# A change to a kernel

A Trainium2 kernel in raw Bass. Each change is traced through the code before it is run; then its result is given, and at the end why.

## The inputs

The reference program's inputs, by name, type and shape:

~~~text
x: float32 [128, 128, 128]
adj: float32 [128, 128, 128]
nodemask: float32 [128, 128]
L0_gnn_W1: float32 [5, 128, 256]
L0_gnn_b1: float32 [5, 256]
L0_gnn_W2: float32 [5, 256, 128]
L0_gnn_b2: float32 [5, 128]
L0_gnn_fusion_w: float32 [5]
L0_ffn_Wg: float32 [8, 128]
L0_ffn_bg: float32 [8]
L0_ffn_W1: float32 [8, 512, 128]
L0_ffn_b1: float32 [8, 512]
L0_ffn_W2: float32 [8, 128, 512]
L0_ffn_b2: float32 [8, 128]
L1_gnn_W: float32 [128, 128]
L1_gnn_b: float32 [128]
L1_ffn_sW1: float32 [128, 128]
L1_ffn_sb1: float32 [128]
L1_ffn_sW2: float32 [128, 128]
L1_ffn_sb2: float32 [128]
L1_ffn_sW3: float32 [128, 128]
L1_ffn_sb3: float32 [128]
L1_ffn_eW1: float32 [4, 128, 128]
L1_ffn_eb1: float32 [4, 128]
L1_ffn_eW2: float32 [4, 128, 64]
L1_ffn_eb2: float32 [4, 64]
L1_ffn_eW3: float32 [4, 64, 128]
L1_ffn_eb3: float32 [4, 128]
L1_ffn_gW: float32 [128, 4]
L1_ffn_gb: float32 [4]
~~~

## The kernel

This version passes the check below. Parts that the changes do not touch are left out, as marked.

~~~python
import numpy as np
import concourse.bass as bass
from concourse import mybir
from contextlib import ExitStack
F32 = mybir.dt.float32
F16 = mybir.dt.float16
F32R = mybir.dt.float32r
I32 = mybir.dt.int32
ALU = mybir.AluOpType
ACT = mybir.ActivationFunctionType
AX = mybir.AxisListType
P = 128
B = 128
N = P
D = P
R = 4
W = R * P
# ... lines 18 to 28 left out
HC = H0 // P
# ... lines 30 to 36 left out
E1 = 4
# ... lines 38 to 40 left out
def consts():
# ... lines 42 to 47 left out
    before = (i[:, None] < i[None, :]).astype(np.float32)
# ... lines 49 to 53 left out
        np.broadcast_to(np.arange(P, dtype=np.float32), (P, P)),
# ... lines 55 to 59 left out
        np.broadcast_to(np.arange(P, dtype=np.float32), (P, P)),
        np.broadcast_to(np.arange(NCOL, dtype=np.float32), (P, NCOL)),
    ], axis=1).astype(np.float16)
    selp = np.zeros((2 * R * E1, R, 2, P), np.float32)
    for k in range(R):
        for e in range(E1):
            selp[k * E1 + e::R * E1, k, e // 2, (e % 2) * 64:(e % 2) * 64 + 64] = 1
# ... lines 67 to 71 left out
def build(nc, x_tok, x_grp, a_grp, w_grp, fus, wg, bg, w_exp, a_t, w_gcn, b_gcn, mask_t,
          w_s, b_s, e_w1, e_w2, e_w3, b_e, b_out, gw, gb, cf_d, ch_d, sel_d, selp_d, out):
    xln_d = nc.dram_tensor("xln_scratch", (B * N, D), F32, kind="Internal").ap()
    y_d = nc.dram_tensor("expert_rows_scratch", (NTP * TILE, D), F32, kind="Internal").ap()
    c_d = [nc.dram_tensor(f"group_rows_scratch{g}", (GB[g] * R * GPT[g] * GN[g], D), F32, kind="Internal").ap()
           for g in range(len(GROUPS))]
    top = ExitStack()
    with top:
        def alloc(ctx, name, shape, dt=F32):
            return ctx.enter_context(nc.sbuf_tensor(name, shape, dt))
        def bank(ctx, name, shape, dt=F32):
            return ctx.enter_context(nc.psum_tensor(name, shape, dt))
        def sem(name):
            return top.enter_context(nc.semaphore(name))
# ... lines 86 to 122 left out
        with ExitStack() as ctx:
# ... lines 124 to 143 left out
            yt = alloc(ctx, "yt", [P, W])
            ht = alloc(ctx, "ht", [P, 2, W])
# ... lines 146 to 151 left out
            p_t = bank(ctx, "p_t", [P, R, D])
            p_h = [bank(ctx, f"p_h{c}", [P, W]) for c in range(2)]
# ... lines 154 to 176 left out
            h_done = sem("g_h_done")
# ... lines 178 to 185 left out
            with nc.Block() as block:
                @block.sync
                def _(sp):
# ... lines 189 to 194 left out
                    def store(j):
                        g, b = batch_of[j]
                        rows = GPT[g] * GN[g]
                        dst = c_d[g][b * R * rows:(b + 1) * R * rows, :].rearrange("(k r) d -> r k d", r=rows)
                        sp.wait_ge(orl_ready, j + 1)
                        sp.dma_start(dst, orl[j % 2][0:rows, :, :]).then_inc(stored[j % 2], 16)
# ... lines 201 to 242 left out
                def _(act):
# ... lines 244 to 247 left out
                    def body(i, p, first, middle, back):
                        j = i + p
                        q = 1 - p
                        if middle:
                            act.wait_ge(t_done, j)
                            nc.scalar.activation(yt[:, :], p_t[:, :, :].rearrange("p r d -> p (r d)"), ACT.Copy)\
                              .then_inc(yt_ready, 1)
                            for c in range(2):
                                act.wait_ge(h_done, 2 * j + c - 1)
                                nc.scalar.activation(ht[:, c, :], p_h[c][:, :], ACT.Relu,
# ... lines 258 to 265 left out
                def _(pe):
                    def body(i, p, first, middle, back):
# ... lines 268 to 289 left out
                        if middle:
                            pe.wait_ge(ys_ready, j)
                            for k in range(R):
                                last = nc.tensor.transpose(p_t[:, k, :], ys[:, k, :], ident)
# ... lines 294 to 302 left out
                        if middle:
                            pe.wait_ge(w_loaded[q], 8 * i + 16 if p else 8 * i)
                            pe.wait_ge(yt_ready, j)
                            for c in range(2):
                                nc.tensor.matmul(p_h[c][:, :], wj[q][:, c * P:(c + 1) * P], yt[:, :],
                                                 start=True, stop=True).then_inc(h_done, 1)
# ... lines 309 to 312 left out
                def _(dve):
# ... lines 314 to 317 left out
                    nc.vector.tensor_scalar(fe[:, :], fw[:, :], fm[:, 0:1], None, ALU.subtract).then_inc(fus_s, 1)
# ... lines 319 to 331 left out
                    def body(i, p, first, middle, back):
# ... lines 333 to 374 left out
                        if first:
# ... lines 376 to 383 left out
                            for k in range(R):
                                last = nc.vector.tensor_scalar(xs[p][:, k, :], xg[p][:, k, :], mv[p][:, k, 0:1],
                                                               dsc[p][:, k:k + 1], ALU.subtract, ALU.mult)
# ... lines 387 to 400 left out
        with ExitStack() as ctx:
# ... lines 402 to 413 left out
            xt = alloc(ctx, "gxt", [P, 2, W])
            p_sel = [bank(ctx, f"p_sel{p}", [P, RG, D]) for p in range(2)]
            p_t = [bank(ctx, f"p_gt{h}", [P, R, D]) for h in range(2)]
# ... lines 417 to 432 left out
            with nc.Block() as block:
# ... lines 434 to 471 left out
                def _(act):
                    def body(i, p, first, second, third, last_):
                        j = i + p
                        if third:
# ... lines 476 to 485 left out
                            for h in range(2):
                                act.wait_ge(t_done, 2 * j - 3 + h)
                                nc.scalar.activation(xt[:, h, :], p_t[h][:, :, :].rearrange("p r d -> p (r d)"),
                                                     ACT.Copy).then_inc(xt_ready, 1)
                    turns4(act, NB, body)
                @block.tensor
                def _(pe):
                    def body(i, p, first, second, third, last_):
# ... lines 494 to 512 left out
                        if third:
                            for h in range(2):
                                pe.wait_ge(xl_ready, 2 * j - 3 + h)
                                for k in range(R):
                                    last = nc.tensor.transpose(p_t[h][:, k, :], xl[p][:, h * R + k, :], ident)
# ... lines 518 to 558 left out
        with ExitStack() as ctx:
# ... lines 560 to 610 left out
            with nc.Block() as block:
# ... lines 612 to 619 left out
                def _(act):
                    iota = ch[:, CH_I:CH_I + P].unsqueeze(2).to_broadcast([P, P, TB])
                    nc.scalar.activation(iota_l[:, :, :], iota, ACT.Copy).then_inc(iota_set, 1)
                    iota = ch[:, CH_H:CH_H + NCOL].unsqueeze(2).to_broadcast([P, NCOL, TB])
                    nc.scalar.activation(iota_c[:, :, :], iota, ACT.Copy).then_inc(iota_set, 1)
                    act.wait_ge(dif_ready, 1)
                    nc.scalar.activation(dif[:, :], dif[:, :], ACT.Exp).then_inc(exp_done, 1)
                    def times_node(m, p):
                        act.wait_ge(hot_s, m + 1)
                        for k in range(2):
                            last = nc.scalar.activation(lp[p][k][:, :, :], hot[k][:, :, :], ACT.Copy,
# ... lines 631 to 672 left out
                def _(dve):
# ... lines 674 to 679 left out
                    flat = lambda t: t[:, :, :].rearrange("p b e -> p (b e)")
                    src = lg
                    for k in range(2):
# ... lines 683 to 690 left out
                        if k == 0:
                            step(nc.vector.scalar_tensor_tensor(flat(lg), flat(mask[0]), BIG, flat(lg),
# ... lines 693 to 695 left out
                    nc.vector.tensor_tensor(dif[:, :], top_s[1][:, :], top_s[0][:, :], ALU.subtract)\
# ... lines 697 to 773 left out
        ws = alloc(top, "ws", [P, 3 * P])
        bs = alloc(top, "bs", [P, 2])
        w1 = alloc(top, "w1", [P, E1, P])
        w2 = alloc(top, "w2", [P, E1, P // 2])
        w3 = alloc(top, "w3", [P, 2, D])
        be = alloc(top, "be", [P, E1 + 2])
        vraw = alloc(top, "vraw", [KV, R, D])
        gws = alloc(top, "gws", [P, E1])
        gbs = alloc(top, "gbs", [P, E1])
        selraw = alloc(top, "selraw", [2 * R * E1, R, 2, P])
        c_loaded = sem("l_consts_loaded")
        NC = 13
        with ExitStack() as ctx:
# ... lines 787 to 790 left out
            xh = [alloc(ctx, f"exh{p}", [P, W], F32R) for p in range(2)]
            xl = [alloc(ctx, f"exl{p}", [P, W], F32R) for p in range(2)]
            hr = [alloc(ctx, f"ehr{k}", [P, W]) for k in range(2)]
            hh = alloc(ctx, "ehh", [P, HC, W], F32R)
            hl = alloc(ctx, "ehl", [P, HC, W], F32R)
            yt = [alloc(ctx, f"eyt{p}", [P, W]) for p in range(2)]
# ... lines 797 to 799 left out
            p_h = [bank(ctx, f"p_eh{c}", [P, W]) for c in range(HC)]
            p_y = [bank(ctx, f"p_ey{p}", [P, W]) for p in range(2)]
# ... lines 802 to 811 left out
            h_done = sem("e_h_done")
# ... lines 813 to 821 left out
            with nc.Block() as block:
                @block.sync
                def _(sp):
                    for dst, src in ((wgcn[:, :], w_gcn), (bgcn[:, :], b_gcn), (maskt[:, :], mask_t),
                                     (ws[:, :], w_s), (bs[:, :], b_s), (w1[:, :, :], e_w1), (w2[:, :, :], e_w2),
                                     (w3[:, :, :], e_w3), (be[:, :], b_e), (vraw[:, :, :], b_out),
                                     (gws[:, :], gw), (gbs[:, :], gb), (selraw[:, :, :, :], selp_d)):
                        sp.dma_start(dst, src).then_inc(c_loaded, 16)
                    dst = y_d.rearrange("(t p) d -> p t d", p=P)
                    with sp.Fori(0, NTP - 1, 2) as i:
                        for p in range(2):
                            sp.wait_ge(yo_ready, i + p + 1)
                            sp.dma_start(dst[:, bass.ds((i + p) * R, R), :], yo[p][:, :, :]).then_inc(stored[p], 16)
# ... lines 835 to 855 left out
                def _(act):
                    def evacuate(j, p):
                        act.wait_ge(x_done, j + 1)
                        nc.scalar.activation(xh[p][:, :], p_x[:, :, :].rearrange("p r d -> p (r d)"), ACT.Copy)\
                          .then_inc(xh_ready, 1)
                    def hidden(j, p, c):
                        act.wait_ge(h_done, HC * j + c + 1)
                        act.wait_ge(hl_ready, HC * j + c + 1)
                        nc.scalar.activation(hr[c % 2][:, :], p_h[c][:, :], ACT.Relu, bias=bc[p][:, c:c + 1])\
                          .then_inc(hr_ready, 1)
                        act.wait_ge(hr_ready, HC * j + c + 1)
                        nc.scalar.activation(hh[:, c, :], hr[c % 2][:, :], ACT.Copy).then_inc(hh_ready, 1)
                    def turned(j, i, p):
                        act.wait_ge(yo_done, j + 1)
                        act.wait_ge(stored[p], 8 * i + 1)
                        nc.scalar.activation(yo[p][:, :, :], p_yo[:, :, :], ACT.Copy).then_inc(yo_ready, 1)
# ... lines 872 to 891 left out
                def _(pe):
# ... lines 893 to 897 left out
                    def parts(dst, w_hi, w_lo, a_hi, a_lo, start, stop):
                        nc.tensor.matmul(dst, w_hi, a_hi, start=start, stop=False)
                        nc.tensor.matmul(dst, w_hi, a_lo, start=False, stop=False)
                        return nc.tensor.matmul(dst, w_lo, a_hi, start=False, stop=stop)
                    def up(j, p, c):
                        parts(p_h[c][:, :], wh[p][:, cols1(c)], wl[p][:, cols1(c)], xh[p][:, :], xl[p][:, :],
                              True, True).then_inc(h_done, 1)
# ... lines 905 to 917 left out
                    def turn(i, p, after, before):
# ... lines 919 to 922 left out
                        up(j, p, 0)
                        if before:
                            down(j - 1, q, 2)
                        up(j, p, 1)
# ... lines 927 to 936 left out
                        up(j, p, 2)
# ... lines 938 to 941 left out
                        up(j, p, 3)
# ... lines 943 to 949 left out
                    turn(NTP - 2, 0, True, True)
                    turn(NTP - 2, 1, False, True)
                    down(NTP - 1, 1, 2)
                    down(NTP - 1, 1, 3)
                    transpose_y(NTP - 1, 1)
                @block.vector
                def _(dve):
                    dve.sem_inc(stored[0], 1)
                    dve.sem_inc(stored[1], 1)
                    dve.sem_inc(hl_ready, 2)
                    def take(j, p, w, half, ready):
                        cols = slice(half * H0, (half + 1) * H0)
                        nc.vector.tensor_copy(wh[p][:, cols], w[:, cols]).then_inc(wh_ready, 1)
                        dve.wait_ge(wh_ready, 2 * j + half + 1)
                        nc.vector.tensor_tensor(wl[p][:, cols], w[:, cols], wh[p][:, cols].bitcast(F32),
                                                ALU.subtract).then_inc(ready, 1)
                    def of_tile(j):
                        e = dve.value_load(texp[0:1, bass.ds(j, 1)], min_val=0, max_val=E0 - 1)
                        return wall[:, bass.ds(e, 1), :].rearrange("p a w -> p (a w)")
                    def take_1(j, p, w):
                        nc.vector.tensor_copy(bc[p][:, :], w[:, WW:EW])
                        take(j, p, w, 0, w1_ready)
                    def x_lo(j, p):
                        dve.wait_ge(xh_ready, j + 1)
                        nc.vector.tensor_tensor(xl[p][:, :], p_x[:, :, :].rearrange("p r d -> p (r d)"),
                                                xh[p][:, :].bitcast(F32), ALU.subtract).then_inc(xl_ready, 1)
                    def h_lo(j, c):
                        dve.wait_ge(hh_ready, HC * j + c + 1)
                        nc.vector.tensor_tensor(hl[:, c, :], hr[c % 2][:, :], hh[:, c, :].bitcast(F32), ALU.subtract)\
                          .then_inc(hl_ready, 1)
                    def rows(j, p):
                        dve.wait_ge(y_done, j + 1)
                        nc.vector.tensor_scalar(yt[p][:, :], p_y[p][:, :], bc[p][:, HC:HC + 1], None,
                                                ALU.add).then_inc(yt_ready, 1)
                    def turn(i, p, after, before):
                        j = i + p
                        q = 1 - p
                        if after and before:
                            w = of_tile(j + 1)
                        h_lo(j, 0)
                        if before:
                            rows(j - 1, q)
                        if after and before:
                            dve.wait_ge(yt_ready, j)
                            take_1(j + 1, q, w)
                        h_lo(j, 1)
                        if after:
                            x_lo(j + 1, q)
                        h_lo(j, 2)
                        if after and before:
                            take(j + 1, q, w, 1, w2_ready)
                        h_lo(j, 3)
                    for t in range(2):
                        w = of_tile(t)
                        take_1(t, t, w)
                        take(t, t, w, 1, w2_ready)
                    x_lo(0, 0)
                    turn(0, 0, True, False)
                    turn(0, 1, True, True)
                    with dve.Fori(2, NTP - 3, 2) as i:
                        turn(i, 0, True, True)
                        turn(i, 1, True, True)
                    turn(NTP - 2, 0, True, True)
                    turn(NTP - 2, 1, False, True)
                    rows(NTP - 1, 1)
        with ExitStack() as ctx:
            NB = B // R
            vout = alloc(ctx, "vout", [KV, R, D], F32R)
            selp = alloc(ctx, "selp", [2 * R * E1, R, 2, P], F32R)
            ones = alloc(ctx, "ones_l", [P, 1])
            at = [alloc(ctx, f"at{p}", [P, R, P]) for p in range(2)]
            yg = [alloc(ctx, f"yg{p}", [P, 2, R, D]) for p in range(2)]
            idx = [alloc(ctx, f"idx{p}", [P, 2, R], I32) for p in range(2)]
            st = [alloc(ctx, f"st_l{k}", [P, R, 6]) for k in range(2)]
            mv = [alloc(ctx, f"mv_l{k}", [P, R, 2]) for k in range(2)]
            pre = [alloc(ctx, f"pre_l{k}", [P, 2 * R]) for k in range(2)]
            root = [alloc(ctx, f"root_l{k}", [P, 2 * R]) for k in range(2)]
            rd = alloc(ctx, "rd", [P, R])
            nb = [alloc(ctx, f"nb{k}", [P, R]) for k in range(2)]
            dm = alloc(ctx, "dm", [P, R])
# ... lines 1030 to 1035 stand in the diff
            he = [alloc(ctx, f"he{e}", [P, W]) for e in range(E1)]
            rp = [alloc(ctx, f"rp{k}", [P, W]) for k in range(2)]
            rc = [alloc(ctx, f"rc{k}", [P, W]) for k in range(2)]
            cw = alloc(ctx, "cw", [P, R, E1])
            cws = alloc(ctx, "cws", [P, P // (R * E1), R, E1], F32R)
            cwt = alloc(ctx, "cwt", [KV, P], F32R)
            outx = [alloc(ctx, f"outx{p}", [P, R, D]) for p in range(2)]
            sm = [alloc(ctx, f"sm{k}", [P, R, E1]) for k in range(6)]
            sv = [alloc(ctx, f"sv{k}", [P, R]) for k in range(8)]
            p_h = [bank(ctx, f"p_lh{k}", [P, W]) for k in range(2)]
            p_t = bank(ctx, "p_lt", [P, R, D])
            p_hl = bank(ctx, "p_hl", [P, R, D])
            p_ag = bank(ctx, "p_ag", [P, R, D])
            p_sm = bank(ctx, "p_sm", [P, 512])
            p_cb = bank(ctx, "p_cb", [P, R, D])
            p_out = bank(ctx, "p_out", [P, R, D])
            LG, CT = 16, P
            flat = lambda t: t[:, :, :].rearrange("p r d -> p (r d)")
            set_ = sem("l_set")
            v_s = sem("l_v_s")
            cw_s = sem("l_cw_s")
            a_loaded = pair("l_a_loaded")
            gathered = pair("l_gathered")
            idx_ready = sem("l_idx_ready")
            a_ready = sem("l_a_ready")
            x2_ready = sem("l_x2_ready")
            deg_done = sem("l_deg_done")
            pre_ready = [sem(f"l_pre_ready{k}") for k in range(2)]
            root_done = [sem(f"l_root_done{k}") for k in range(2)]
            nb_ready = [sem(f"l_nb_ready{k}") for k in range(2)]
            ln = [sem(f"l_norm_steps{k}") for k in range(2)]
            x3_ready = sem("l_x3_ready")
            rd_ready = sem("l_rd_ready")
            weigh = sem("l_weigh_steps")
            sx = sem("l_router_steps")
            xn_ready = [sem(f"l_xn_ready{k}") for k in range(2)]
# ... lines 1072 to 1077 stand in the diff
            gr_ready = sem("l_gr_ready")
            lg_done = sem("l_lg_done")
            d_ready = sem("l_d_ready")
            exp_done = sem("l_exp_done")
            cw_ready = sem("l_cw_ready")
            ct_done = sem("l_ct_done")
            cwt_ready = sem("l_cwt_ready")
            cb_done = sem("l_cb_done")
            h_done = sem("l_h_done")
            h_ready = sem("l_h_ready")
            rc_ready = sem("l_rc_ready")
            out_done = sem("l_out_done")
            out_ready = sem("l_out_ready")
            stored = pair("l_stored")
            SX = 17
            with nc.Block() as block:
                @block.sync
                def _(sp):
                    def load(j, p):
                        sp.dma_start(at[p][:, :, :], a_t[:, bass.ds(R * j, R), :]).then_inc(a_loaded[p], 16)
                    def store(j, p):
                        sp.wait_ge(out_ready, j + 2)
                        sp.dma_start(out.rearrange("b n d -> n b d")[:, bass.ds(R * j, R), :], outx[p][:, :, :])\
                          .then_inc(stored[p], 16)
                    load(0, 0)
                    load(1, 1)
                    sp.wait_ge(ag_done, 1)
                    load(2, 0)
                    with sp.Fori(0, NB - 5, 2) as i:
                        for p in range(2):
                            sp.wait_ge(ag_done, i + p + 2)
                            load(i + p + 3, 1 - p)
                            store(i + p, p)
                    sp.wait_ge(ag_done, NB - 2)
                    load(NB - 1, 1)
                    for j in range(NB - 4, NB):
                        store(j, j % 2)
                    for p in range(2):
                        sp.wait_ge(stored[p], 8 * NB + 1)
                @block.gpsimd
                def _(pool):
                    def gather(j, p):
                        nc.gpsimd.tensor_copy(idx[p][:, :, :], pos_i[:, :, bass.ds(R * j, R)]).then_inc(idx_ready, 1)
                        pool.wait_ge(idx_ready, j + 1)
                        pool.sem_inc(passed, 1)
                        for c in range(2):
                            for k in range(R):
                                pool.indirect_dma_start(
                                    out=yg[p][:, c, k, :], out_offset=None, in_=y_d,
                                    in_offset=bass.IndirectOffsetOnAxis(ap=idx[p][:, c, k:k + 1], axis=0))\
                                    .then_inc(gathered[p], 16)
                    def plus_one(j, p, n):
                        pool.wait_ge(a_loaded[p], n)
                        nc.gpsimd.tensor_tensor(at[p][:, :, :], at[p][:, :, :],
                                                ident.unsqueeze(1).to_broadcast([P, R, P]), ALU.add)\
                          .then_inc(a_ready, 1)
                    def roots(n, k):
                        pool.wait_ge(pre_ready[k], n)
                        w = (2 - k) * R
                        nc.gpsimd.tensor_tensor(root[k][:, 0:w], pre[k][:, 0:w], mhalf[:, 0:w], ALU.pow)\
                          .then_inc(root_done[k], 1)
                    gather(0, 0)
                    plus_one(0, 0, 16)
                    gather(1, 1)
                    plus_one(1, 1, 16)
                    roots(1, 0)
                    pool.wait_ge(x2_ready, 2)
                    gather(2, 0)
                    with pool.Fori(1, NB - 4, 2) as i:
                        for p in range(2):
                            j = i + p
                            plus_one(j + 1, p, 8 * i + 24)
                            roots(j, 1)
                            roots(j + 1, 0)
                            pool.wait_ge(x2_ready, 2 * j + 2)
                            gather(j + 2, 1 - p)
                    plus_one(NB - 2, 0, 8 * NB)
                    roots(NB - 3, 1)
                    roots(NB - 2, 0)
                    pool.wait_ge(x2_ready, 2 * (NB - 3) + 2)
                    gather(NB - 1, 1)
                    plus_one(NB - 1, 1, 8 * NB)
                    for j in (NB - 2, NB - 1):
                        roots(j, 1)
                        roots(j + 1, 0)
                    roots(NB, 1)
                @block.scalar
                def _(act):
                    act.sem_inc(stored[0], 1)
                    act.sem_inc(stored[1], 1)
                    act.wait_ge(set_, 2)
                    def relu(c, u, dst, bias):
                        act.wait_ge(h_done, 8 * c + u + 1)
                        nc.scalar.activation(dst, p_h[u % 2][:, :], ACT.Relu, bias=bias).then_inc(h_ready, 1)
                    def normalise(j, k, scale):
                        act.wait_ge(nb_ready[k], j + 1)
                        act.sem_inc(passed, 1)
                        for r in range(R):
                            last = nc.scalar.activation(
                                xn[k][:, r, :], xtok[:, bass.ds(R * j + r, 1), :].rearrange("p a d -> p (a d)"),
                                ACT.Identity, scale=scale[:, r:r + 1], bias=nb[k][:, r:r + 1])
                        last.then_inc(xn_ready[k], 1)
                    def body(i, p, first, middle, back):
                        j = i + p
                        if middle:
                            act.wait_ge(t_done, 2 * j - 1)
                            nc.scalar.activation(x3t[:, :], flat(p_t), ACT.Copy).then_inc(x3t_ready, 1)
                        if back:
                            relu(j - 2, 0, he[0][:, :], be[:, 0:1])
                            act.wait_ge(d_ready, 2 * j - 3)
                            nc.scalar.activation(sm[1][:, :, :], sm[1][:, :, :], ACT.Exp).then_inc(exp_done, 1)
                            relu(j - 2, 1, he[1][:, :], be[:, 1:2])
                        if middle:
                            act.wait_ge(ag_done, j)
                            for k in range(R):
                                last = nc.scalar.activation(gr[:, k, :], p_ag[:, k, :], ACT.Relu, scale=dm[:, k:k + 1])
                            last.then_inc(gr_ready, 1)
                        if back:
                            relu(j - 2, 2, he[2][:, :], be[:, 2:3])
                            relu(j - 2, 3, he[3][:, :], be[:, 3:4])
                            act.wait_ge(d_ready, 2 * j - 2)
                            nc.scalar.activation(sv[4][:, :], sv[4][:, :], ACT.Exp).then_inc(exp_done, 1)
                            relu(j - 2, 4, hs[0][:, :], bs[:, 0:1])
                            relu(j - 2, 5, rp[0][:, :], be[:, E1:E1 + 1])
                            relu(j - 2, 6, rp[1][:, :], be[:, E1 + 1:E1 + 2])
                            act.wait_ge(ct_done, j - 1)
                            nc.scalar.activation(cwt[0:3 * R * E1, :], p_sm[0:3 * R * E1, CT:CT + P], ACT.Copy)\
                              .then_inc(cwt_ready, 1)
                            relu(j - 2, 7, hs[1][:, :], bs[:, 1:2])
# ... lines 1207 to 1212 stand in the diff
                    turns3(act, NB, body)
                @block.tensor
                def _(pe):
                    def product(c, u, mms):
                        pe.wait_ge(h_ready, 8 * c + u + 1)
                        for dst, lhs, rhs in mms:
                            last = nc.tensor.matmul(dst, lhs, rhs, start=True, stop=True)
                        last.then_inc(h_done, 1)
                    def spread(dst, pair_):
                        for k in range(R):
# ... lines 1223 to 1230 stand in the diff
                                       (p_h[u % 2][64:128, :], w2[:, a + 1, :], he[a + 1][:, :])])
                    def body(i, p, first, middle, back):
                        j = i + p
                        c = j - 2
# ... lines 1235 to 1245 stand in the diff
                                last = nc.tensor.matmul(p_hl[:, k, :], x3t[:, k * P:(k + 1) * P], wgcn[:, :],
                                                        start=True, stop=True)
                            last.then_inc(hl_done, 1)
                        if first:
                            if back:
                                pe.wait_ge(sx, SX * c + 1)
                            pe.wait_ge(a_ready, j + 1)
                            for k in range(R):
                                last = nc.tensor.matmul(p_sm[:, k:k + 1], at[p][:, k, :], ones[:, :],
# ... lines 1255 to 1261 stand in the diff
                                last = nc.tensor.matmul(p_ag[:, k, :], at[q][:, k, :], gg[:, k, :],
# ... lines 1263 to 1271 stand in the diff
                            product(c, 7, [(p_h[1][:, :], ws[:, P:2 * P], hs[0][:, :])])
                            pe.wait_ge(cw_ready, j - 1)
                            nc.tensor.transpose(p_sm[:, CT:CT + P],
                                                cws[:, :, :, :].rearrange("p c r e -> p (c r e)").bitcast(F32),
                                                ident).then_inc(ct_done, 1)
                            pe.wait_ge(cwt_ready, j - 1)
                            spread(p_cb, 0)
                            spread(p_hl, 1)
                            pe.wait_ge(out_ready, c + 1)
                            nc.tensor.matmul(flat(p_out), cwt[:, :], flat(vout), start=True, stop=False)
                            pe.wait_ge(h_ready, 8 * c + 10)
                            for k in range(R):
                                nc.tensor.matmul(p_out[:, k, :], hs[1][:, k * P:(k + 1) * P], ws[:, 2 * P:3 * P],
                                                 start=False, stop=False)
                        if middle:
                            pe.wait_ge(xn_ready[1], j)
                            for k in range(R):
                                last = nc.tensor.transpose(p_t[:, k, :], xn[1][:, k, :], ident)
                            last.then_inc(t_done, 1)
                        if back:
                            for u in range(2):
                                pe.wait_ge(rc_ready, 2 * c + u + 1)
                                for k in range(R):
                                    last = nc.tensor.matmul(p_out[:, k, :], rc[u][:, k * P:(k + 1) * P], w3[:, u, :],
                                                            start=False, stop=(u == 1 and k == R - 1))
                            last.then_inc(out_done, 1)
                        if middle:
                            pe.wait_ge(x4t_ready, j)
                            for k in range(R):
                                last = nc.tensor.matmul(p_sm[:, LG + k * E1:LG + (k + 1) * E1],
# ... lines 1302 to 1307 stand in the diff
                    dve.sem_inc(h_ready, 2)
                    dve.sem_inc(out_ready, 1)
                    nc.vector.memset(ones[:, :], 1.0).then_inc(set_, 1)
                    nc.vector.memset(outx[1][:, 0, :], 1.0)
                    nc.vector.memset(outx[0][:, 0, :], 0.0).then_inc(v_s, 1)
                    dve.wait_ge(v_s, 1)
                    nc.vector.tensor_copy(cwt[:, :], outx[1][0:KV, 0, :])
                    nc.vector.tensor_copy(cws[:, :, :, :].rearrange("p c r e -> p (c r e)"), outx[0][:, 0, :])\
                      .then_inc(set_, 1)
                    nc.vector.tensor_copy(selp[:, :, :, :], selraw[:, :, :, :])
                    nc.vector.tensor_copy(vout[:, :, :], vraw[:, :, :]).then_inc(v_s, 1)
                    dve.wait_ge(v_s, 2)
                    for a, b in ((32, 64), (96, 97)):
# ... lines 1321 to 1326 stand in the diff
                    def largest(src, v):
                        return nc.vector.tensor_reduce(v[:, :], src[:, :, :], AX.X, ALU.max)
                    def same(dst, src, v):
                        return nc.vector.tensor_tensor(dst[:, :, :], src[:, :, :], over(v), ALU.is_equal)
                    def times(dst, src, w):
                        return nc.vector.tensor_tensor(dst[:, :, :], src[:, :, :], w, ALU.mult)
                    def body(i, p, first, middle, back):
                        j = i + p
                        b = j - 1
                        def router(ins):
                            ins.then_inc(sx, 1)
                        def after(n):
                            dve.wait_ge(sx, SX * (j - 2) + n)
                        def choice(c, r):
                            ins = nc.vector.scalar_tensor_tensor(row(j, r), yg[p][:, c, r, :],
                                                                 prob[:, c, bass.ds(R * j + r, 1)], row(j, r),
                                                                 ALU.mult, ALU.add)
                            if r == R - 1:
                                ins.then_inc(x2_ready, 1)
                        def gcn_rows(r):
                            ins = nc.vector.scalar_tensor_tensor(gg[:, r, :], bgcn[:, :],
                                                                 root[0][:, R + r:R + r + 1], p_hl[:, r, :],
                                                                 ALU.mult, ALU.add)
                            if r == R - 1:
                                ins.then_inc(gg_ready, 1)
                        def stats(n, k, r):
                            ins = nc.vector.bn_stats(st[k][:, r, :], row(n, r))
# ... lines 1354 to 1359 stand in the diff
                                                           gbs[:, :].unsqueeze(1).to_broadcast([P, R, E1]), ALU.add))
                        if first:
                            dve.wait_ge(gathered[p], 64 * i + 128)
                            choice(0, 0)
                        if back:
                            after(1)
                            router(largest(sm[0], sv[0]))
                        if first:
                            choice(0, 1)
                        if back:
                            after(2)
                            nc.vector.tensor_tensor(sm[1][:, :, :], sm[0][:, :, :], over(sv[0]), ALU.subtract)\
                              .then_inc(d_ready, 1)
                        if first:
                            choice(0, 2)
                        if middle:
                            dve.wait_ge(hl_done, j)
                            gcn_rows(0)
                            gcn_rows(1)
                        if back:
                            dve.wait_ge(exp_done, 2 * j - 3)
                            router(nc.vector.tensor_reduce(sv[1][:, :], sm[1][:, :, :], AX.X, ALU.add))
                        if middle:
                            gcn_rows(2)
                        if back:
                            after(3)
                            router(nc.vector.reciprocal(sv[1][:, :], sv[1][:, :]))
                        if middle:
                            gcn_rows(3)
                        if back:
                            after(4)
                            router(times(sm[2], sm[1], over(sv[1])))
                        if first:
                            choice(0, 3)
                        if back:
                            after(5)
                            router(largest(sm[2], sv[2]))
                        if first:
                            dve.wait_ge(deg_done, j + 1)
                            nc.vector.tensor_scalar(pre[0][:, R:2 * R], p_sm[:, 0:R], 1e-8, None, ALU.add)
                            dve.wait_ge(x2_ready, 2 * j + 1)
                            choice(1, 0)
                        if back:
                            after(6)
                            router(same(sm[4], sm[2], sv[2]))
                        if first:
                            choice(1, 1)
                        if back:
                            after(7)
                            router(times(sm[4], sm[4], pri))
                        if first:
                            choice(1, 2)
                        if back:
                            after(8)
                            router(largest(sm[4], sv[7]))
                        if first:
                            choice(1, 3)
                        if back:
                            after(9)
                            router(same(sm[3], sm[4], sv[7]))
                        if first:
                            dve.wait_ge(x2_ready, 2 * j + 2)
                            dve.sem_inc(passed, 1)
                            stats(j, 0, 0)
                        if back:
                            after(10)
                            router(nc.vector.scalar_tensor_tensor(flat(sm[2]), flat(sm[3]), BIG, flat(sm[2]),
                                                                  ALU.mult, ALU.add))
                        if first:
                            stats(j, 0, 1)
                        if back:
                            after(11)
                            router(largest(sm[2], sv[3]))
                        if middle:
                            dve.wait_ge(gr_ready, j)
                            batch = xtok[:, bass.ds(R * b, R), :]
                            nc.vector.tensor_tensor(batch, batch, gr[:, :, :], ALU.add).then_inc(x3_ready, 1)
                        if back:
                            after(12)
                            nc.vector.tensor_tensor(sv[4][:, :], sv[3][:, :], sv[2][:, :], ALU.subtract)\
# ... lines 1440 to 1500 left out
                        if back:
                            dve.wait_ge(cw_s, 2 * j - 2)
                            nc.vector.tensor_tensor(cws[:, 1, :, :], cw[:, :, :], cws[:, 0, :, :].bitcast(F32),
                                                    ALU.subtract).then_inc(cw_ready, 1)
# ... lines 1505 to 1512 left out
                        if back:
                            dve.wait_ge(h_ready, 8 * j - 8)
                            dve.wait_ge(cb_done, 2 * j - 3)
                            nc.vector.tensor_tensor(rc[0][:, :], rp[0][:, :], flat(p_cb), ALU.mult)\
                              .then_inc(rc_ready, 1)
                        if back:
                            dve.wait_ge(h_ready, 8 * j - 7)
                            dve.wait_ge(cb_done, 2 * j - 2)
                            nc.vector.tensor_tensor(rc[1][:, :], rp[1][:, :], flat(p_hl), ALU.mult)\
# ... lines 1522 to 1537 left out
def layout(x, adj, nodemask, L0_gnn_W1, L0_gnn_b1, L0_gnn_W2, L0_gnn_b2, L0_gnn_fusion_w, L0_ffn_Wg, L0_ffn_bg,
# ... lines 1539 to 1565 left out
        np.zeros((P, E0, 1), f)], axis=2)
    b_out = np.zeros((KV, R, D), f)
    for k in range(R):
        for c in range(3):
            b_out[(c * R + k) * E1:(c * R + k + 1) * E1, k, :] = L1_ffn_eb3
# ... lines 1571 to 1596 left out
~~~

## The check

Each version is built for the chip and then run in the instruction-level simulator with its race detector on. The run must end, and the outputs must be finite and agree with the reference within bounds. A version can fail by a data race, a semaphore race, a deadlock, NaN or inf, wrong values, a read of memory that it has not written, or a refusal by the build. The simulator fills memory that was never written with NaN and refuses most reads of bytes that still belong to an earlier tile.

## Change 1, to the kernel above

~~~diff
--- before.py
+++ after.py
@@ -1030,6 +1030,10 @@
             xn = [alloc(ctx, f"xn{k}", [P, R, D]) for k in range(2)]
             x3t = alloc(ctx, "x3t", [P, W])
             x4t = alloc(ctx, "x4t", [P, W])
+            x4h = alloc(ctx, "x4h", [P, W], F32R)
+            x4l = alloc(ctx, "x4l", [P, W], F32R)
+            w1h = alloc(ctx, "w1h", [P, E1 + 1, P], F32R)
+            w1l = alloc(ctx, "w1l", [P, E1 + 1, P], F32R)
             gg = alloc(ctx, "gg", [P, R, D])
             gr = alloc(ctx, "gr", [P, R, D])
             hs = [alloc(ctx, f"hs{k}", [P, W]) for k in range(2)]
@@ -1072,6 +1076,10 @@
             t_done = sem("l_t_done")
             x3t_ready = sem("l_x3t_ready")
             x4t_ready = sem("l_x4t_ready")
+            x4h_ready = sem("l_x4h_ready")
+            x4l_ready = sem("l_x4l_ready")
+            w1_s = sem("l_w1_s")
+            w1_split = sem("l_w1_split")
             hl_done = sem("l_hl_done")
             gg_ready = sem("l_gg_ready")
             ag_done = sem("l_ag_done")
@@ -1207,6 +1215,7 @@
                         if middle:
                             normalise(j - 1, 1, root[1])
                             act.wait_ge(t_done, 2 * j)
+                            nc.scalar.activation(x4h[:, :], flat(p_t), ACT.Copy).then_inc(x4h_ready, 1)
                             nc.scalar.activation(x4t[:, :], flat(p_t), ACT.Copy).then_inc(x4t_ready, 1)
                         if first:
                             normalise(j, 0, rd)
@@ -1223,8 +1232,12 @@
                             last = nc.tensor.matmul(dst[:, k, :], selp[:, k, pair_, :], cwt[0:2 * R * E1, :],
                                                     start=True, stop=True)
                         last.then_inc(cb_done, 1)
-                    def up(c, e):
-                        product(c, e, [(p_h[e % 2][:, :], w1[:, e, :], x4t[:, :])])
+                    def up(c, u, e):
+                        pe.wait_ge(h_ready, 8 * c + u + 1)
+                        dst = p_h[u % 2][:, :]
+                        nc.tensor.matmul(dst, w1h[:, e, :], x4h[:, :], start=True, stop=False)
+                        nc.tensor.matmul(dst, w1h[:, e, :], x4l[:, :], start=False, stop=False)
+                        nc.tensor.matmul(dst, w1l[:, e, :], x4h[:, :], start=False, stop=True).then_inc(h_done, 1)
                     def second(c, u, pair_):
                         a = 2 * pair_
                         product(c, u, [(p_h[u % 2][0:64, :], w2[:, a, :], he[a][:, :]),
@@ -1235,11 +1248,14 @@
                         q = 1 - p
                         if middle:
                             pe.wait_ge(xn_ready[0], j)
+                            if back:
+                                pe.wait_ge(x4l_ready, j - 1)
                             for k in range(R):
                                 last = nc.tensor.transpose(p_t[:, k, :], xn[0][:, k, :], ident)
                             last.then_inc(t_done, 1)
                         if back:
-                            up(c, 0)
+                            pe.wait_ge(x4l_ready, j - 1)
+                            up(c, 0, 0)
                         if middle:
                             pe.wait_ge(x3t_ready, j)
                             for k in range(R):
@@ -1255,7 +1271,7 @@
                                                         start=True, stop=True)
                             last.then_inc(deg_done, 1)
                         if back:
-                            up(c, 1)
+                            up(c, 1, 1)
                         if middle:
                             pe.wait_ge(gg_ready, j)
                             for k in range(R):
@@ -1263,9 +1279,9 @@
                                                         start=True, stop=True)
                             last.then_inc(ag_done, 1)
                         if back:
-                            up(c, 2)
-                            up(c, 3)
-                            product(c, 4, [(p_h[0][:, :], ws[:, 0:P], x4t[:, :])])
+                            up(c, 2, 2)
+                            up(c, 3, 3)
+                            up(c, 4, E1)
                         if back:
                             second(c, 5, 0)
                             second(c, 6, 1)
@@ -1302,6 +1318,7 @@
                                                         x4t[:, k * P:(k + 1) * P], gws[:, :], start=True, stop=True)
                             last.then_inc(lg_done, 1)
                     pe.wait_ge(set_, 4)
+                    pe.wait_ge(w1_split, 1)
                     turns3(pe, NB, body)
                 @block.vector
                 def _(dve):
@@ -1321,6 +1338,12 @@
                         hi = vout[a:b, :, :].bitcast(F32)
                         nc.vector.tensor_tensor(vout[a:b, :, :], vraw[a:b, :, :], hi, ALU.subtract)\
                           .then_inc(set_, 1)
+                    nc.vector.tensor_copy(w1h[:, 0:E1, :], w1[:, :, :])
+                    nc.vector.tensor_copy(w1h[:, E1, :], ws[:, 0:P]).then_inc(w1_s, 1)
+                    dve.wait_ge(w1_s, 1)
+                    nc.vector.tensor_tensor(w1l[:, 0:E1, :], w1[:, :, :], w1h[:, 0:E1, :].bitcast(F32), ALU.subtract)
+                    nc.vector.tensor_tensor(w1l[:, E1, :], ws[:, 0:P], w1h[:, E1, :].bitcast(F32), ALU.subtract)\
+                      .then_inc(w1_split, 1)
                     pri = cf[:, CF_PRI + E0 - E1:CF_PRI + E0].unsqueeze(1).to_broadcast([P, R, E1])
                     over = lambda v: v[:, :].unsqueeze(2).to_broadcast([P, R, E1])
                     row = lambda j, r: xtok[:, bass.ds(R * j + r, 1), :].rearrange("p a d -> p (a d)")
@@ -1354,6 +1377,9 @@
                             if r == R - 1:
                                 ins.then_inc(ln[k], 1)
                         if back:
+                            dve.wait_ge(x4h_ready, j - 1)
+                            nc.vector.tensor_tensor(x4l[:, :], flat(p_t), x4h[:, :].bitcast(F32), ALU.subtract)\
+                              .then_inc(x4l_ready, 1)
                             dve.wait_ge(lg_done, j - 1)
                             router(nc.vector.tensor_tensor(sm[0][:, :, :],
                                                            p_sm[:, LG:LG + R * E1].rearrange("p (r e) -> p r e", e=E1),
~~~

### Trace

1. The hunks, in order.
- Allocations: SBUF `x4h`, `x4l` [P, W] and `w1h`, `w1l` [P, E1+1, P], all F32R.
- Semaphores: `x4h_ready`, `x4l_ready`, `w1_s`, `w1_split`.
- ScalarE, `middle`: a new Copy of `flat(p_t)` into `x4h` (`x4h_ready` +1), ahead of the Copy into `x4t` (`x4t_ready` +1).
- TensorE `up(c, u, e)`: three accumulating matmuls into `p_h[u % 2]` from `w1h`, `w1l`, `x4h`, `x4l`.
- TensorE: `wait_ge(x4l_ready, j - 1)` before the `xn[0]` transposes into `p_t` and before `up(c, 0, 0)`.
- `up(c, 1, 1)`.
- `up(c, 2, 2)`, `up(c, 3, 3)`; `up(c, 4, E1)` replaces the `ws[:, 0:P]` product.
- TensorE waits `w1_split >= 1` before the loop.
- VectorE prologue: split of `w1` and `ws[:, 0:P]` into `w1h`/`w1l`.
- VectorE, `back`: waits `x4h_ready >= j - 1`, reads `p_t` and `x4h`, writes `x4l`; this stands above `dve.wait_ge(lg_done, j - 1)`.

2. Turn structure. NB = 128/4 = 32. `turns3` is left out. The counts show the pattern: `middle` handles batch j-1 (`normalise(j - 1, 1, root[1])`) and `back` handles c = j-2. So `middle` runs for j = 1..32 and `back` for j = 2..33. After ScalarE's turn j, `x4h_ready` = `x4t_ready` = j. After VectorE's turn j, `x4l_ready` = j-1.

3. Weight split. `w1h[:, 0:E1, :]` and `w1h[:, E1, :]` are written, with `w1_s` on the second copy, and `dve.wait_ge(w1_s, 1)` stands before the subtractions. The Trainium skill, page PSUM — Partial Sum Buffer, states that the VectorE queue is strict FIFO and that an increment attached to an engine instruction fires on its completion. Both copies are therefore behind the wait. TensorE reads `w1h`/`w1l` only after `w1_split >= 1`. All five slabs (0..3 and E1 = 4) are written before any read. The wait on `c_loaded` for `w1` and `ws` is in lines left out.

4. Operand legality and values. The three-term product is hi·hi + hi·lo + lo·hi, with `start=True` only on the first matmul. One group writes one bank of 512 fp32 columns per call. The `x4l` subtraction has one PSUM input (`p_t`) and one SBUF input, both starting at partition 0. Slab E1 holds `ws[:, 0:P]`, matching the product it replaces, and u = 4 gives `p_h[0]` as before. The wait `h_ready >= 8*c + u + 1` and one `h_done` increment per call are kept, so 8 increments per turn remain. SBUF grows by 2×2048 + 2×2560 = 9216 bytes per partition; the total cannot be formed.

5. Can TensorE overwrite `p_t` before VectorE has read it? In turn j-1, TensorE writes `p_t` twice: `xn[0]` (`t_done` = 2j-3) and `xn[1]` (`t_done` = 2j-2). VectorE's turn j reads the second content. The next write is the `xn[0]` transposes of turn j, which wait `x4l_ready >= j - 1`. For j = 2 that is 1, the increment of VectorE's turn 2. For j = 17 it is 16. For j = 32 it is 31. Turn 33 has no transposes into `p_t`. In turn 1 `back` is false and no VectorE read is pending. The new wait closes this.

6. Can ScalarE overwrite `x4h` while it is still read? The write of turn j waits `t_done >= 2*j`, raised by the `xn[1]` transposes of turn j. Those follow `up(c, 0..4)` of turn j, and matmuls complete in program order on TensorE, a transpose being a matmul. VectorE's read of `x4h` in turn j precedes `x4l_ready` = j-1, which TensorE awaited earlier in that turn. Both readers are done.

7. Can VectorE overwrite `x4l` while `up` reads it? The write in turn j waits `x4h_ready >= j - 1`, which follows `t_done >= 2j - 2`, which follows the `up` calls of turn j-1. Ordered through that chain. TensorE's read of `x4h` in turn j sits behind `x4l_ready >= j - 1`, hence behind `x4h_ready >= j - 1`.

8. Is there a cycle? TensorE's turn j needs `x4l_ready` = j-1, the first thing VectorE does in turn j. That needs `x4h_ready` = j-1 from ScalarE's turn j-1, which needs `t_done` = 2j-2 from TensorE's turn j-1. Every arrow points to an earlier turn. VectorE's next wait, `lg_done >= j - 1`, comes from the end of TensorE's turn j-1, which does not need `x4l_ready` = j-1. No deadlock follows from the new waits. Each new semaphore has a single incrementing instruction, so no wait can be met by a wrong increment.

9. Neighbours of the new ScalarE copy. The order at the end of turn j-1 is:
`activation(x4h[:, :], flat(p_t), ACT.Copy).then_inc(x4h_ready, 1)`
`activation(x4t[:, :], flat(p_t), ACT.Copy).then_inc(x4t_ready, 1)`
`p_t` is [P, R, D] fp32, 2048 bytes per partition: one whole bank on all four quadrants. VectorE is released by the first line and reads `flat(p_t)`. ScalarE runs the second line, reading the same bank, directly after the first. Does any printed line order VectorE's read against the `x4t` copy?

10. Test for j = 2. ScalarE's turn 1 raises `x4h_ready` to 1 and starts the `x4t` copy. VectorE's turn 2 begins with `wait_ge(x4h_ready, 1)` and then the subtraction. The wait that implies `x4t_ready >= 1` is `lg_done >= 1`, since TensorE waits `x4t_ready` before the router matmuls, but it stands after the subtraction. Earlier VectorE waits in turn 1 cannot cover it in the printed lines: `lg_done` is awaited only at the head of `back`, `x4t_ready` only on TensorE, and the `h_ready`, `cb_done`, `exp_done`, `gr_ready` and `hl_done` values come from instructions before the `xn[1]` transposes. Lines 1440 to 1500, 1505 to 1512 and 1522 on are left out. In the other direction, the `x4t` copy waits on nothing from VectorE's turn 2. The same holds at j = 17 and at j = 33. The two reads are unordered.

11. Is read against read a fault? The same PSUM page states that two engines on one bank × quadrant at once raise `PSUM_COLLISION`, ScalarE read with VectorE read included, and that colliding readers mostly get wrong data. This is a bank conflict on `p_t`.

12. Weighing. The write-after-read and read-after-write hazards on `p_t`, `x4h`, `x4l`, `w1h` and `w1l` close with the waits quoted, no cycle appears, and the arithmetic is kept. One fault stands: the ScalarE copy into `x4t` and the VectorE subtraction into `x4l` read bank `p_t` with no ordering, on every schedule, first at VectorE's turn j = 2. The uncertainty is whether the detector counts two readers of one bank as a conflict. The forecast is a data race of the PSUM bank kind.

Verdict before the run: it fails with a data race (chance of passing: 27 in 100).

### Result

The version failed with a data race.

~~~text
PsumBankConflict: PSUM bank conflict (core 0): DVE READ(p_lt) and the earlier Activation READ(p_lt) both use PSUM bank 2, partitions 0-31, and nothing orders them: the earlier instruction is Activation instruction #995 and engine DVE is only synchronized with Activation instructions through #994.
Prior Instruction I-3281 : ACT Activation out=[dt.float32@x4t_set:[[512, 128], [1, 512]]] in=[dt.float32@p_lt_set:[[512, 128], [1, 512]], 0, 1, 0] func=ActivationFunctionType.Copy  update:S[l_x4t_ready]++1
Current Instruction I-4144 : DVE TensorTensor wait:S[l_x4h_ready]>=R[DVE_tmp_4141] out=[dt.float32r@x4l_set:[[512, 128], [1, 512]]] in=[dt.float32@p_lt_set:[[512, 128], [1, 512]], dt.float32@x4h_set:[[512, 128], [1, 512]]] op=AluOpType.subtract  update:S[l_x4l_ready]++1
  Fi
~~~

## Trying a fix

Steps 9 to 11 found this. The earlier reader of `p_lt` is the `x4t` copy, Activation #995; DVE, released by `x4h_ready`, knows only #994, the `x4h` copy. The repair tried here makes that release follow both ScalarE reads, which swapping the two copies does.

~~~diff
--- before.py
+++ after.py
@@ -1216,6 +1216,6 @@
                             normalise(j - 1, 1, root[1])
                             act.wait_ge(t_done, 2 * j)
+                            nc.scalar.activation(x4t[:, :], flat(p_t), ACT.Copy).then_inc(x4t_ready, 1)
                             nc.scalar.activation(x4h[:, :], flat(p_t), ACT.Copy).then_inc(x4h_ready, 1)
-                            nc.scalar.activation(x4t[:, :], flat(p_t), ACT.Copy).then_inc(x4t_ready, 1)
                         if first:
                             normalise(j, 0, rd)
~~~

`x4h_ready` now rises after both ScalarE reads of `p_t`, so the subtraction waits for both. `x4t_ready` may release the router matmuls while the `x4h` copy runs, but they write `p_sm`, and the next transposes into `p_t` wait for `x4l_ready`. ScalarE's next read of `p_t` follows those transposes. No count or space changes and no cycle appears. The remaining risk is a second fault hidden by the early stop, such as one in left-out lines. Chance of passing: 88 in 100.

The patched version passed the check.

The pass confirms that `x4h_ready`, raised after both ScalarE reads, orders the subtraction; the patched version was not run on a chip. It cures the fault: both copies, the split and every wait stay. What it gives up is the overlap of the `x4t` copy with VectorE's read, the overlap that was the fault. The `x4h` copy now stands behind the `x4t` copy. No other printed place needs the same mend.

## Why change 1 failed

The rule is in the Trainium skill, page PSUM — Partial Sum Buffer: two engines on one bank × quadrant collide, reads against reads included. Before the change the only printed accesses to `p_t` beside ScalarE's were TensorE's transposes, ordered through `t_done`, `x3t_ready` and `x4t_ready`. By the same page a run on a chip would be at risk: such an overlap raises `PSUM_COLLISION`, status 1004, and colliding readers mostly get wrong data (this kernel not run on a chip).

The trace in hindsight. Steps 9 to 11 decided it and hold. One sentence of step 8 is false: not every arrow points to an earlier turn, since TensorE's turn j waits on VectorE's turn j. The chain still leads back to turn j-1, and the patched version keeps both of TensorE's waits on `x4l_ready` and ends. The result settles the doubt in step 12: the detector counts two readers of one bank as a conflict. It also shows that, at the reported turn, the VectorE lines left out in step 10 hold no wait covering the `x4t` copy. Step 2 inferred the turn ranges without `turns3`, and step 3 rested on the unseen `c_loaded` wait; the patched version keeps the weight split as it was and passes. The message does not print the turn, so "first at VectorE's turn j = 2" is likely rather than shown.

To carry over. When a change adds a second engine as reader of a PSUM bank, list every access by the other engines to the same bank and quadrants, reads included, and check that each is ordered either before the new read or after it. An access that is to come before is ordered only if a wait of the new reader covers it: a wait on the first of two ScalarE copies does not cover the second.
